# A change to a kernel

A Trainium2 kernel in raw Bass. Each change is traced through the code before it is run; then its result is given, and at the end why.

## The inputs

The reference program's inputs, by name, type and shape:

~~~text
x: float32 [16, 256, 512]
ctx_1024: float32 [16, 256, 256]
fside_BxSx2_0: float32 [16, 256, 2]
g_xattn: float32 [1]
g_ffn: float32 [1]
L0_xattn_Wq: float32 [512, 512]
L0_xattn_Wkv: float32 [256, 1024]
L0_xattn_Wout: float32 [512, 512]
L0_xattn_bout: float32 [512]
L0_ffn_gate_w: float32 [512, 8]
L0_ffn_up_w: float32 [512, 2048]
L0_ffn_down_w: float32 [2048, 512]
L0_ffn_expert_weight: float32 [512, 512]
L0_ffn_ln_gamma: float32 [512]
L0_ffn_ln_beta: float32 [512]
~~~

## The kernel

This version passes the check below. Parts that the changes do not touch are left out, as marked.

~~~python
from contextlib import ExitStack
import numpy as np
import concourse.bass as bass
from concourse import mybir
from concourse.alu_op_type import AluOpType as ALU
F32 = mybir.dt.float32
F32R = mybir.dt.float32r
ACT = mybir.ActivationFunctionType
AX = mybir.AxisListType
P = 128
B, S, D = 16, 256, 512
CD = 256
NH, HD = 32, 16
INTER, NEXP = 2048, 8
EPS = 1e-5
ROPE_BASE = 10000.0
POS = 2
HALF = HD // POS // 2
ANG = POS * HALF
TT = S // P
KC = D // P
CC = CD // P
NT = B * TT
STEPS = NH // 2
GROUPS = NH // 4
SCALE = 1.0 / float(np.sqrt(HD))
MC = INTER // P
BLK = 512
NB = B * S // BLK
UT = BLK // P
INC = 16
Q_PARTS = (0, 1, 0)
K_PARTS = (0, 0, 1)
ROWS_A = 3 * HD
ROWS_B = ROWS_A + 2
STACK_DMAS = len(Q_PARTS) * 2
HALF_ROWS = P // 2
PAIR = P // (4 * HD)
PASSES = ((0, 0), (1, 0), (0, 1))
DELAY = 3
SCHEDULE = {
# ... lines 42 to 58 left out
BANK = {
# ... lines 60 to 63 left out
LAG = {
# ... lines 65 to 67 left out
}
OPENING = (
    ("X0", 0), ("K0", 0), ("Q0", 0), ("X1", 0), ("kT0", 0), ("K1", 0), ("Q1", 0),
    ("X0", 1), ("qT0", 0), ("K0", 1), ("kT1", 0), ("qT1", 0), ("Q0", 1),
    ("X1", 1), ("kT0", 1), ("K1", 1), ("Q1", 1), ("kT1", 1), ("qT0", 1), ("qT1", 1),
)
FIRST = {0: ("V1",), 2: ("V0",), 11: ("m0",)}
ORDER = {bank: [x for s in sorted(SCHEDULE) for x in SCHEDULE[s] if x[-1] != "<" and BANK[x] == bank]
         for bank in "PMT"}
CUT = [x[:-1] for names in SCHEDULE.values() for x in names if x[-1] == "<"]
TWO_STEP = ("X0", "X1", "qT0", "qT1", "kT0", "kT1", "aT0", "aT1", "m0", "m1")
ROPES = ("K0", "Q0", "K1", "Q1")
A_JOBS = ("a00", "a10", "a01", "a11")
X_AT = (6, 8, 10, 12)
LOOP_FROM = 2
def live(name, i):
    return not isinstance(i, int) or (2 if LAG[name] == 2 else 0) <= i + LAG[name] < B
def names_at(i, s):
    return FIRST.get(s, ()) if isinstance(i, int) and i == -1 else SCHEDULE[s]
def opened(name, b):
    return isinstance(b, int) and (name, b) in OPENING
def first_maxima(b, u):
    return isinstance(b, int) and b == 0 and u < STEPS - DELAY
def before(names, i):
    if isinstance(i, int):
        return sum(live(x, j) for j in range(-2, i) for x in names)
    return before(names, LOOP_FROM) + len(names) * (i - LOOP_FROM)
def number(name, b, two_step=False):
    i = b - LAG[name]
    names = [x for x in ORDER[BANK[name]] if not two_step or x in TWO_STEP]
    return before(names, i) + sum(live(x, i) for x in names[:names.index(name) + 1])
def total(bank):
    return sum(B - (2 if LAG[x] == 2 else 0) for x in ORDER[bank])
def some(count):
    return not isinstance(count, int) or count > 0
def within(b):
    return not isinstance(b, int) or 0 <= b < B
def flamingo_gated(nc, x, ctxT, posT, g_x, g_f, wq, wkv, wout, bout, gate, up, down, wexp, gamma, beta, out):
# ... lines 106 to 108 left out
    x1_d = nc.dram_tensor("x1_scratch", [NT, P, D], F32, kind="Internal").ap()
    with ExitStack() as stack:
        def sem(name):
            return stack.enter_context(nc.semaphore(name))
        def bank(name, shape):
            return stack.enter_context(nc.psum_tensor(name, shape, F32))
# ... lines 115 to 121 left out
        opening_banks = [pP[:, :], pM[:, :], pT[:, :], pA[:, 0, :], pA[:, 1, :], pB[:, 0, :], pB[:, 1, :]]
# ... lines 123 to 126 left out
        def keep(name, shape, dt=F32):
            return stack.enter_context(nc.sbuf_tensor(name, shape, dt))
        ident = keep("ident", [P, P])
# ... lines 130 to 138 left out
        def sb1(name, shape, dt=F32):
            return first.enter_context(nc.sbuf_tensor(name, shape, dt))
# ... lines 141 to 143 left out
        st_q, st_k = [None, None], [None, None]
        st_q[0] = sb1("stq0", [P, STEPS, S], F32R)
        st_k[0] = sb1("stk0", [P, STEPS, S], F32R)
        qT = [sb1(f"qT{i}", [P, KC, S], F32R) for i in range(2)]
        kT = [sb1(f"kT{i}", [P, KC, S], F32R) for i in range(2)]
        ctx_raw = sb1("ctx_raw", [P, CC, S])
        ctx_s = [[sb1(f"ctx{i}{j}", [P, CC, S], F32R) for j in range(2)] for i in range(2)]
        xin = [sb1(f"xin{i}", [P, D]) for i in range(2)]
        xn = sb1("xn", [P, D])
        xnT = [sb1(f"xnT{i}", [P, KC, P], F32R) for i in range(2)]
        rot_q0 = sb1("rot_q0", [P, D])
        rot_k = sb1("rot_k", [P, D])
        rot2 = sb1("rot2", [P, D])
        mT = [sb1(f"mT{i}", [NH // 2, S], F32R) for i in range(2)]
        rot_q1 = sb1("rot_q1", [P, D])
        st_q[1] = sb1("stq1", [P, STEPS, S], F32R)
        st_k[1] = sb1("stk1", [P, STEPS, S], F32R)
        probs = sb1("probs", [P, 4, 2, TT, S])
        v_s = [sb1(f"v{i}", [P, TT, NH, HD + 1]) for i in range(2)]
        wo_s = [sb1(f"wo{i}", [P, KC, D], F32R) for i in range(2)]
        av_s = sb1("av_s", [P, GROUPS, S])
# ... lines 165 to 171 left out
        sin_t = sb1("sin_t", [P, NT, 2, ANG, PAIR])
        rot = {"Q0": rot_q0, "Q1": rot_q1, "K0": rot_k, "K1": rot_k}
        ones = st_q[1][:, 0, :].bitcast(F32)
        raw1 = [probs[:, k // 2, k % 2, :, :].rearrange("p t s -> p (t s)") for k in range(8)]
        raw1 += [attn[0][:], attn[1][:], xres[0][:], xres[1][:]]
        rot_k1 = raw1[0]
        def rot_of(name, b):
            return rot_k1 if opened(name, b) and name == "K1" else rot[name][:]
        pos_s = av_s[:, 0, 0:NT * POS].rearrange("p (n a) -> p n a", a=POS)
        ang = av_s[:, 1, 0:NT * ANG].rearrange("p (n a j) -> p n a j", a=POS, j=HALF)
        turns = av_s[:, 2, 0:NT * ANG].rearrange("p (n a j) -> p n a j", a=POS, j=HALF)
        sin_a = av_s[:, 3, 0:NT * ANG].rearrange("p (n k) -> p n k", k=ANG)
        cos_a = av_s[:, 4, 0:NT * ANG].rearrange("p (n k) -> p n k", k=ANG)
        first.close()
        second = ExitStack()
        def sb2(name, shape, dt=F32):
            return second.enter_context(nc.sbuf_tensor(name, shape, dt))
# ... lines 189 to 238 left out
        xn_made = sem("xn_made")
        p_done = sem("p_done")
        p_taken = sem("p_taken")
        p_hi = sem("p_hi")
        roped = sem("roped")
        st_in = {x: [sem(f"st_in_{x}{h}") for h in range(2)] for x in "qk"}
        a_done = sem("a_done")
        max_done = sem("max_done")
        m_done = sem("m_done")
        m_taken = sem("m_taken")
        m_hi = sem("m_hi")
        m_in = sem("m_in")
        b_done = sem("b_done")
# ... lines 252 to 296 left out
            chunks.append((wkv[c * P:(c + 1) * P, D:2 * D], wv_s, c))
        for c in range(KC):
            chunks.append((wout[c * P:(c + 1) * P, :], wo_s, c))
        assert len(chunks) == W1
        EARLY = CC + KC
        split_before = {"Q0": KC - 2, "V1": EARLY - 2, "O0": W1 - CC - 2}
        def done_of(name, b):
            if opened(name, b):
                return o_done, OPENING.index((name, b)) + 1
            return done[BANK[name]], number(name, b)
        def taken_of(name, b):
            if opened(name, b):
                return o_taken, OPENING.index((name, b)) + 1
            return taken[BANK[name]], number(name, b)
# ... lines 311 to 324 left out
        def planned(plan, i, s):
            return plan.get((i, s)) if isinstance(i, int) else None
        def w_at(m):
            return ffn_chunks[ahead_w + 3 * m:ahead_w + 3 * (m + 1)]
        def ffn_chunk(key):
            kind, m = key
            if kind == "up":
                return up_d[:, :, m * P:(m + 1) * P], [w[:, :, m * P:(m + 1) * P] for w in up_s]
            if kind == "dn":
                return down[m * P:(m + 1) * P, :], [w[:, m, :] for w in dn_s]
            return wexp[m * P:(m + 1) * P, :], [w[:, m, :] for w in ex_s]
        def raw2(k, key):
            r = y_s[:, k % 4, :]
            return r.rearrange("p (c n) -> p c n", c=KC) if key[0] == "up" else r
        def alone(eng):
            eng.sem_inc(passed, 1)
        block = stack.enter_context(nc.Block())
        def phase1(eng, iteration, ahead=0):
            for i in range(-1, 2):
                iteration(i, i)
            with eng.Fori(0, (B - 4) // 2 - ahead) as trip:
                iteration(2 * trip + 2, 0)
                iteration(2 * trip + 3, 1)
            for i in range(B - 2 - 2 * ahead, B + 1):
                iteration(i, i)
        @block.sync
        def _(sp):
            def load_x(b, t):
                n = b * TT + t
                if some(n - 1):
                    sp.wait_ge(xn_made, n - 1)
                alone(sp)
                sp.dma_start(xin[t][:], xt_d[n]).then_inc(x_in[t], INC)
            def load_ctx(b):
                if some(b):
                    sp.wait_ge(ctx_split, 2 * b)
                alone(sp)
                sp.dma_start(ctx_raw[:], ctx_d[b]).then_inc(ctx_in, INC)
            def load_stack(b, par, half, x):
                if some((b - 2) * STEPS + 8 * (half + 1)):
                    sp.wait_ge(b_done, (b - 2) * STEPS + 8 * (half + 1))
                    alone(sp)
                slots = slice(8 * half, 8 * half + 8)
                dst, src, parts = (st_q[par], qT, Q_PARTS) if x == "q" else (st_k[par], kT, K_PARTS)
                sp.wait_ge(*taken_of(x + "T1", b))
                alone(sp)
                for r, part in enumerate(parts):
                    for q in range(2):
                        row, low = 64 * q + r, HALF_ROWS * half + PAIR * HD * q
                        sp.dma_start(dst[row:row + ROWS_A - r:len(parts), slots, :].rearrange("d (l c) s -> d l (c s)", c=KC).bitcast(F32),
                                     src[part][low:low + PAIR * HD, :, :].rearrange("p c s -> p (c s)").bitcast(F32)
                                     ).then_inc(st_in[x][half], INC)
            def load_max(b, par, half):
                sp.wait_ge(taken[BANK[f"m{half}"]], number(f"m{half}", b))
                for part in range(2):
                    for q in range(2):
                        row = 64 * q + ROWS_A + part
                        sp.dma_start(st_q[par][row:row + 1, 8 * half:8 * half + 8, :].bitcast(F32),
                                     mT[part][q:NH // 2:2, :].bitcast(F32)).then_inc(m_in, INC)
            def store_x1(b, t):
                sp.wait_ge(taken[BANK[f"O{t}"]], number(f"O{t}", b))
                alone(sp)
                sp.dma_start(x1_d[b * TT + t], xres[t][:]).then_inc(x1_out[t], INC)
            def iteration(i, par):
# ... lines 389 to 397 left out
                if within(bt):
                    for t in range(TT):
# ... lines 400 to 402 left out
                        if isinstance(bt, int) and bt == 0:
                            sp.wait_ge(w_lo, W1 - CC - 2)
                        alone(sp)
                        sp.dma_start(xres[t][:], xt_d[n]).then_inc(res_in[t], INC)
# ... lines 407 to 431 left out
            def load_raw(low, high):
                for k in range(low, high):
                    sp.dma_start(raw1[k], chunks[k][0]).then_inc(w_raw[k], INC)
            def load_fx(n):
                if some(n):
                    sp.wait_ge(x_done, x_job(n - 1) + 1)
                alone(sp)
                sp.dma_start(fx[:], x1_d[n]).then_inc(fx_in, INC)
            def x_job(n):
                return (UT + 2) * (n // UT) + n % UT
            def load_w(key):
                k = chunk_no[key]
                if k >= W1 + 4:
                    sp.wait_ge(f_lo, k - W1 - 3)
                sp.dma_start(raw2(k, key), ffn_chunk(key)[0]).then_inc(f_raw[k % 4], INC)
            def first_loads():
                sp.wait_ge(b_done, STEPS * (B - 1))
                sp.wait_ge(roped, len(ROPES) * B)
                sp.wait_ge(taken[BANK["qT1"]], number("qT1", B - 1))
                for x in "qk":
                    for half in range(2):
                        sp.wait_ge(st_in[x][half], STACK_DMAS * INC * B)
                sp.wait_ge(taken[BANK["V0"]], number("V0", B - 1))
                for t in range(TT):
                    sp.wait_ge(x1_out[t], INC * (BLK // S))
                sp.dma_start(g_gamma[:], gamma.partition_broadcast(P)).then_inc(f_small, INC)
                sp.dma_start(g_beta[:], beta.partition_broadcast(P)).then_inc(f_small, INC)
                sp.dma_start(gt_raw[:], gate.rearrange("(c p) e -> p c e", p=P)).then_inc(f_small, INC)
# ... lines 460 to 476 left out
            sp.dma_start(g_att[:], g_x.partition_broadcast(P)).then_inc(small_in, INC)
            sp.dma_start(g_ffn[:], g_f.partition_broadcast(P)).then_inc(small_in, INC)
            sp.dma_start(gbout[:], bout.partition_broadcast(P)).then_inc(small_in, INC)
            load_raw(EARLY, W1)
            load_x(1, 1)
            sp.wait_ge(k_ones, 4 * INC)
            for x in "kq":
                for half in range(2):
                    load_stack(0, 0, half, x)
            load_x(2, 0)
            load_x(2, 1)
            load_ctx(2)
            for x in "kq":
                for half in range(2):
                    load_stack(1, 1, half, x)
            load_max(0, 0, 0)
            phase1(sp, iteration, ahead=1)
            for t in range(TT):
                sp.wait_ge(x1_out[t], INC * B)
            def next_fx(j, u):
                sp.wait_ge(x_done, (UT + 2) * (j + 1) + u if u else (UT + 2) * (j + 1))
                alone(sp)
                sp.dma_start(fx[:], x1_d[(j + 1) * UT + u]).then_inc(fx_in, INC)
# ... lines 500 to 531 left out
        def _(pool):
            nc.gpsimd.memset(ident[:], 0.0).then_inc(ident_made, 1)
            nc.gpsimd.memset(neg_half[:], -0.5)
            for i in range(2):
                last = nc.gpsimd.memset(v_s[i][:, :, :, HD:HD + 1], 1.0)
            last.then_inc(consts_made, 1)
            nc.gpsimd.memset(ones, 1.0).then_inc(ones_made, 1)
            pool.wait_ge(ident_made, 1)
            nc.gpsimd.affine_select(out=ident[:], in_=ident[:], compare_op=ALU.not_equal, fill=1.0, base=0,
                                    pattern=[[-1, P]], channel_multiplier=1).then_inc(ident_made, 1)
            def inv_std(count):
                pool.wait_ge(mv_made, count)
                if some(count - 1):
                    pool.wait_ge(rstd_made, count - 1)
                alone(pool)
                nc.gpsimd.tensor_scalar_add(var_eps[:], meanvar[:, 1:2], EPS).then_inc(ve_made, 1)
                pool.wait_ge(ve_made, count)
                nc.gpsimd.tensor_tensor(rstd[:], var_eps[:], neg_half[:], ALU.pow).then_inc(rstd_made, 1)
            def rope_sum(b, name):
                pool.wait_ge(*taken_of(name, b))
                t1 = rot_of(name, b)
                nc.gpsimd.tensor_tensor(t1, t1, rot2[:], ALU.add).then_inc(roped, 1)
            def split_ctx(b, par):
                pool.wait_ge(ctx_in, INC * (b + 1))
                hi, lo = ctx_s[par]
                if some(b - 1):
                    pool.wait_ge(done[BANK["V0"]], number("V0", b - 2))
                alone(pool)
                nc.gpsimd.tensor_copy(hi[:], ctx_raw[:]).then_inc(ctx_split, 1)
                pool.wait_ge(ctx_split, 2 * b + 1)
                nc.gpsimd.tensor_tensor(lo[:], ctx_raw[:], hi[:].bitcast(F32), ALU.subtract).then_inc(ctx_split, 1)
            def iteration(i, par):
                b2, bt = i + 2, i - 1
# ... lines 565 to 568 left out
                if within(bt):
                    if isinstance(i, int) and bt == 0:
                        pool.wait_ge(bias_made, 1)
                    for t in range(TT):
                        pool.wait_ge(res_in[t], INC * (bt + 1))
                        nc.gpsimd.tensor_tensor(xres[t][:], xres[t][:], gbout[:], ALU.add).then_inc(res_made, 1)
                if prepares:
                    for name in ROPES[1:]:
# ... lines 577 to 580 left out
                if isinstance(i, int) and i == B - 1:
                    for u in range(UT):
                        inv_std(NT + u + 1)
            def split_weights(low, high):
                for k in range(low, high):
                    pool.wait_ge(w_hi, k + 1)
                    _, dst, c = chunks[k]
                    nc.gpsimd.tensor_tensor(dst[1][:, c, :], raw1[k], dst[0][:, c, :].bitcast(F32),
                                            ALU.subtract).then_inc(w_lo, 1)
            inv_std(1)
            split_ctx(0, 0)
            inv_std(2)
            split_weights(CC + 2, EARLY)
            rope_sum(0, "K0")
            split_ctx(1, 1)
            rope_sum(0, "Q0")
            inv_std(3)
            rope_sum(0, "K1")
            rope_sum(0, "Q1")
# ... lines 600 to 605 left out
            phase1(pool, iteration, ahead=1)
            def ffn_inv_std(count):
                inv_std(NT + count)
            def for_output(j, u, count):
                r = fres[u % 2]
                pool.wait_ge(fres_in[u % 2], INC * (2 * j + u // 2 + 1))
                nc.gpsimd.tensor_tensor(r[:], r[:], g_beta[:], ALU.add).then_inc(fres_made, 1)
                ffn_inv_std(count)
            pool.wait_ge(gb_made, 2)
            def fblock(j, first_block=False, last=False):
                done = 2 * UT * j
                if not first_block:
                    for u in range(UT):
                        for_output(j - 1, u, done + u + 1)
                if not last:
                    for u in range(UT):
                        ffn_inv_std(done + UT + u + 1)
# ... lines 623 to 630 left out
        def _(act):
            def round_weights(low, high):
                for k in range(low, high):
                    act.wait_ge(w_raw[k], INC)
                    nc.scalar.copy(chunks[k][1][0][:, chunks[k][2], :], raw1[k]).then_inc(w_hi, 1)
            def later_setup():
                act.wait_ge(small_in, INC * 3)
                nc.scalar.activation(g_att[:], g_att[:], ACT.Tanh).then_inc(gates_made, 1)
                nc.scalar.activation(g_ffn[:], g_ffn[:], ACT.Tanh).then_inc(gates_made, 1)
            def job(name, i, par):
                if not live(name, i) or (name not in TWO_STEP and name[0] != "V"):
                    return
                b, par, bank = i + LAG[name], (par + LAG[name]) % 2, BANK[name]
                psum = {"P": pP, "M": pM, "T": pT}[bank]
                evacuate(name, b, par, psum[:, :], taken[bank] if name[0] == "V" else hi_made[bank])
            def evacuate(name, b, par, psum, made):
                t = int(name[-1])
                act.wait_ge(*done_of(name, b))
                turned_psum = psum.rearrange("p (c s) -> p c s", c=KC)
                cut = slice(t * P, (t + 1) * P)
                if name[0] == "V":
                    if some(b - 1):
                        act.wait_ge(av_done, GROUPS * (b - 1))
                    nc.scalar.copy(v_s[par][:, t, :, 0:HD],
                                   psum.rearrange("p (h e) -> p h e", h=NH)).then_inc(made, 1)
                elif name[0] == "m":
                    if some(2 * b + t):
                        act.wait_ge(m_in, 4 * INC * (2 * b + t))
                    nc.scalar.copy(mT[0][:], psum[0:NH // 2, 0:S]).then_inc(made, 1)
                elif name[0] == "X":
                    nc.scalar.copy(xnT[0][:], turned_psum).then_inc(made, 1)
                elif name[0] == "a":
                    nc.scalar.copy(aT[0][:], turned_psum).then_inc(made, 1)
                else:
                    if some(b) and t == 0:
                        for half in range(2):
                            act.wait_ge(st_in[name[0]][half], STACK_DMAS * INC * b)
                            alone(act)
                    if name[0] == "q":
                        nc.scalar.mul(qT[0][:, :, cut], turned_psum, SCALE).then_inc(made, 1)
                    else:
                        nc.scalar.copy(kT[0][:, :, cut], turned_psum).then_inc(made, 1)
            def take_av(b, g):
                act.wait_ge(av_done, GROUPS * b + g + 1)
                if some(b):
                    freed = "a10" if g < GROUPS // 2 else "a11"
                    act.wait_ge(done[BANK[freed]], number(freed, b - 1))
                nc.scalar.copy(av_s[:, g, :], pO[:, 0:S]).then_inc(av_taken, 1)
            def split(key):
                k = chunk_no[key]
                act.wait_ge(f_raw[k % 4], INC * ((k - W1) // 4 + 1))
                nc.scalar.copy(ffn_chunk(key)[1][0], raw2(k, key)).then_inc(w_hi, 1)
            def turned(j, par, u):
                act.wait_ge(x_done, (UT + 2) * j + u + 1)
                src = pX0 if isinstance(j, int) and j == 0 else pX
                nc.scalar.copy(fT[par][0][:, :, u * P:(u + 1) * P],
                               src.rearrange("p (c s) -> p c s", c=KC)).then_inc(x_hi, 1)
            def iteration(i, par):
                for s in range(STEPS):
                    for name in names_at(i, s - 1) if s else names_at(i - 1, STEPS - 1):
                        if name[-1] != "<":
                            job(name, i if s else i - 1, par if s else par + 1)
                    if within(i):
                        if isinstance(i, int) and i == 0 and s == 0:
                            act.wait_ge(w_lo, W1 - CC - 2)
                        act.wait_ge(b_done, STEPS * i + s + 1)
                        if some(GROUPS * i + s // 2 - 1):
                            act.wait_ge(av_done, GROUPS * i + s // 2 - 1)
                        nc.scalar.activation(probs[:, s % 4, :, :, :].rearrange("p a b s -> p a (b s)"),
                                             pB[:, :, :], ACT.Exp).then_inc(exp_done, 1)
                    if s % 2 == 0 and s and within(i):
                        take_av(i, s // 2 - 1)
# ... lines 703 to 710 left out
                if isinstance(i, int) and i == B - 1:
                    act.wait_ge(f_small, 3 * INC)
                    nc.scalar.copy(gt_s[:, :, 0:NEXP], gt_raw[:]).then_inc(gt_hi, 1)
            act.wait_ge(consts_made, 1)
            nc.scalar.activation(warm[:], neg_half[:], ACT.Sin)
            round_weights(0, CC)
            for n, (name, b) in enumerate(OPENING):
                if name in TWO_STEP:
                    evacuate(name, b, b, opening_banks[n % len(opening_banks)], o_hi)
                if n == 0:
                    round_weights(CC, CC + 2)
                    angle, turn = (a.rearrange("p n a j -> p n (a j)").unsqueeze(3).to_broadcast([P, NT, ANG, PAIR])
                                   for a in (ang, turns))
                    act.wait_ge(setup, 8)
                    for side, sign in enumerate((-1.0, 1.0)):
                        nc.scalar.activation(cos_t[:, :, side, :, :], turn, ACT.Sin)
                        nc.scalar.activation(sin_t[:, :, side, :, :], angle, ACT.Sin, scale=sign).then_inc(tables, 1)
                    round_weights(CC + 2, EARLY)
                if (name, b) == ("kT0", 0):
                    round_weights(EARLY, W1)
            later_setup()
            phase1(act, iteration)
            for t in range(TT):
                act.wait_ge(x1_out[t], INC * B)
            def fblock(j, par, first_block=False, last=False):
                for m in range(MC):
# ... lines 737 to 747 left out
                    if m == 1:
                        act.wait_ge(x_done, (UT + 2) * j + UT + 1)
                        nc.scalar.copy(gl, pX[0:2 * NEXP, :]).then_inc(x_taken, 1)
                    if not last and m in X_AT:
                        turned(j + 1, (par + 1) % 2, X_AT.index(m))
# ... lines 753 to 757 left out
            def expert_out(j, par, u):
                act.wait_ge(e_done, UT * j + u + 1)
                act.wait_ge(route_made, j + 1)
                if isinstance(j, int) and j == 0:
                    act.wait_ge(f_lo, len(ffn_chunks))
                else:
                    act.wait_ge(out_out[u], INC * j)
                nc.scalar.activation(y_s[:, u, :], pE, ACT.Copy,
                                     scale=route[par % 2][:, u:u + 1]).then_inc(e_taken, 1)
# ... lines 767 to 772 left out
        def _(pe):
            pe.wait_ge(ident_made, 2)
            pe.wait_ge(o_zeroed, 1)
            pe.wait_ge(consts_made, 1)
            def product(dst, lhs, rhs, chunks_, half=None):
                low = chunks_ // 2 if half == 1 else 0
                high = chunks_ // 2 if half == 0 else chunks_
                for c in range(low, high):
                    for a, w in PASSES:
                        last = nc.tensor.matmul(dst, lhs(a, c), rhs(w, c), start=(c == 0 and (a, w) == PASSES[0]),
                                                stop=(c == chunks_ - 1 and (a, w) == PASSES[-1]))
                return last
            def turn(dst, src):
                for c in range(KC):
                    last = nc.tensor.transpose(dst[:, c * P:(c + 1) * P], src(c), ident[:])
                return last
# ... lines 789 to 796 left out
                        pe.wait_ge(w_lo, split_before[name])
                    if some(number(name, b) - 1):
                        pe.wait_ge(taken[bank], number(name, b) - 1)
                last = compute(name, b, par, psum[:, :], half)
                if half != 0:
                    last.then_inc(done[bank], 1)
            def opening():
                banks = len(opening_banks)
                for n, (name, b) in enumerate(OPENING):
                    if (name, b) == ("K0", 0):
                        pe.wait_ge(wk_lo, CC)
                    if (name, b) == ("Q0", 0):
                        pe.wait_ge(wk_lo, CC + 2)
                        pe.wait_ge(w_lo, split_before["Q0"])
                    if n >= banks:
                        pe.wait_ge(o_taken, n - banks + 1)
                    if name[0] == "Q":
                        pe.wait_ge(*taken_of("X" + name[-1], b))
                    compute(name, b, b, opening_banks[n % banks]).then_inc(o_done, 1)
                pe.wait_ge(o_taken, len(OPENING))
            def compute(name, b, par, psum, half=None):
                t = int(name[-1])
                if name[0] == "X":
                    pe.wait_ge(xn_made, TT * b + t + 1)
                    last = turn(psum, lambda c: xn[:, c * P:(c + 1) * P])
                elif name[0] == "Q":
                    last = product(psum, lambda a, c: xnT[a][:, c, :], lambda w, c: wq_s[w][:, c, :], KC, half)
                elif name[0] == "K":
                    pe.wait_ge(ctx_split, 2 * b + 2)
                    last = product(psum, lambda a, c: ctx_s[par][a][:, c, t * P:(t + 1) * P],
                                   lambda w, c: wk_s[w][:, c, :], CC, half)
                elif name[0] == "V":
                    last = product(psum, lambda a, c: ctx_s[par][a][:, c, t * P:(t + 1) * P],
                                   lambda w, c: wv_s[w][:, c, :], CC, half)
                elif name[0] == "O":
                    last = product(psum, lambda a, c: aT[a][:, c, :], lambda w, c: wo_s[w][:, c, :], KC, half)
                elif name[0] in "qk":
                    rope = name[0].upper() + name[-1]
                    pe.wait_ge(roped, len(ROPES) * b + ROPES.index(rope) + 1)
                    last = turn(psum, lambda c: rot_of(rope, b)[:, c * P:(c + 1) * P])
                elif name[0] == "m":
                    pe.wait_ge(max_done, STEPS * b + 8 * (t + 1))
                    for u in range(TT):
                        last = nc.tensor.transpose(psum[0:NH // 2, u * P:(u + 1) * P],
                                                   mneg[par][:, u, t * 16:(t + 1) * 16], ident[:])
                elif name[:2] == "aT":
                    last = turn(psum, lambda c: attn[t][:, c * P:(c + 1) * P])
                else:
                    u = int(name[1])
                    pe.wait_ge(av_taken, GROUPS * b + GROUPS // 2 * (t + 1))
                    last = turn(psum, lambda c: av_s[:, GROUPS // 2 * t + c, u * P:(u + 1) * P])
                return last
            def logits_a(b, par, s):
                if s % 8 == 0:
                    for x in "kq":
                        pe.wait_ge(st_in[x][s // 8], INC * STACK_DMAS * (b + 1))
                        alone(pe)
                two = first_maxima(b, s)
                if some(STEPS * b + s - (1 if two else 0)):
                    pe.wait_ge(max_done, STEPS * b + s - (1 if two else 0))
                psum = pB if two and s % 2 else pA
                for t in range(TT):
                    for q in range(2):
                        rows = slice(64 * q, 64 * q + ROWS_A)
                        last = nc.tensor.matmul(psum[:, q, t * S:(t + 1) * S], st_q[par][rows, s, t * P:(t + 1) * P],
                                                st_k[par][rows, s, :], start=True, stop=True)
                last.then_inc(a_done, 1)
            def logits_b(b, par, s):
                if s % 8 == 0:
                    pe.wait_ge(m_in, 4 * INC * (2 * b + s // 8 + 1))
                if some(STEPS * b + s):
                    pe.wait_ge(exp_done, STEPS * b + s)
                for t in range(TT):
                    for q in range(2):
                        rows = slice(64 * q, 64 * q + ROWS_B)
                        last = nc.tensor.matmul(pB[:, q, t * S:(t + 1) * S], st_k[par][rows, s, t * P:(t + 1) * P],
                                                st_q[par][rows, s, :], start=True, stop=True)
                last.then_inc(b_done, 1)
            def times_v(b, par, g):
                pe.wait_ge(exp_done, STEPS * b + 2 * g + 2)
                if g == 0:
                    pe.wait_ge(taken[BANK["V0"]], number("V0", b))
                if some(GROUPS * b + g):
                    pe.wait_ge(av_taken, GROUPS * b + g)
                for t in range(TT):
                    for j in range(4):
                        last = nc.tensor.matmul(pO[32 * j:32 * j + HD + 1, 0:S], v_s[par][:, t, 4 * g + j, :],
                                                probs[:, (2 * g + j // 2) % 4, j % 2, t, :],
                                                start=(t == 0), stop=(t == TT - 1))
                last.then_inc(av_done, 1)
            def turned(j, u):
                n = UT * j + u
                pe.wait_ge(fxn_made, n + 1)
                start = isinstance(j, int) and j == 0
                if start and u == 0:
                    pe.wait_ge(p_taken, total("P"))
                if some((UT + 2) * j + u):
                    pe.wait_ge(x_taken, (UT + 2) * j + u)
                turn(pX0 if start else pX, lambda c: fx[:, c * P:(c + 1) * P]).then_inc(x_done, 1)
# ... lines 896 to 913 left out
            def routing(j, par):
                pe.wait_ge(x_taken, (UT + 2) * j + UT)
                for c in range(KC):
                    for w in range(2):
                        last = nc.tensor.matmul(pX[0:2 * NEXP, :], gt_s[:, c, :], fT[par][w][:, c, :],
                                                start=(c == 0 and w == 0), stop=(c == KC - 1 and w == 1))
                last.then_inc(x_done, 1)
            def routing_turned(j):
                pe.wait_ge(x_taken, (UT + 2) * j + UT + 1)
                alone(pe)
                for u in range(UT):
                    last = nc.tensor.transpose(pX[:, 2 * u * NEXP:2 * (u + 1) * NEXP], gl[:, u * P:(u + 1) * P],
                                               ident[0:2 * NEXP, 0:2 * NEXP])
                last.then_inc(x_done, 1)
            def hidden(j, par, m, first_block):
                a = MC * j + m
                if some(a - 1):
                    pe.wait_ge(relu_made, a - 1)
                if m == 0:
                    pe.wait_ge(x_taken, (UT + 2) * j + UT)
                if first_block:
                    pe.wait_ge(f_lo, chunk_no["up", m] - W1 + 1)
                product(pU[m % 2], lambda x_, c: up_s[x_][:, c, m * P:(m + 1) * P],
                        lambda w, c: fT[par][w][:, c, :], KC).then_inc(u_done, 1)
# ... lines 938 to 952 left out
            def expert(j, par, u, first_block):
                if first_block:
                    pe.wait_ge(f_lo, chunk_no["ex", KC - 1] - W1 + 1)
                if first_block and u == 0:
                    pe.wait_ge(t_taken, total("T"))
                if some(UT * j + u):
                    pe.wait_ge(e_taken, UT * j + u)
                product(pE, lambda a, c: fT[par][a][:, c, u * P:(u + 1) * P], lambda w, c: ex_s[w][:, c, :],
                        KC).then_inc(e_done, 1)
# ... lines 962 to 983 left out
        def _(dve):
            nc.vector.memset(pO[:, :], 0.0).then_inc(o_zeroed, 1)
            def split_weights(low, high):
                for k in range(low, high):
                    dve.wait_ge(w_hi, k + 1)
                    _, dst, c = chunks[k]
                    nc.vector.tensor_tensor(dst[1][:, c, :], raw1[k], dst[0][:, c, :].bitcast(F32),
                                            ALU.subtract).then_inc(wk_lo, 1)
            def angles():
                dve.wait_ge(pos_in, INC)
                for j in range(HALF):
                    freq = float(np.float32(ROPE_BASE ** (-j / HALF)))
                    last = nc.vector.tensor_scalar(ang[:, :, :, j], pos_s, freq, None, ALU.mult)
                last.then_inc(setup, 1)
# ... lines 998 to 1015 left out
            def mean_var(src, count):
                if some(count - 1):
                    dve.wait_ge(mv_made, count - 1)
                nc.vector.bn_stats(stats[:], src).then_inc(st_made, 1)
                dve.wait_ge(st_made, count)
                if some(count - 1):
                    dve.wait_ge(rstd_made, count - 1)
                alone(dve)
                nc.vector.bn_aggr(meanvar[:], stats[:]).then_inc(mv_made, 1)
            def normalise(dst, src, count):
                dve.wait_ge(rstd_made, count)
                return nc.vector.tensor_scalar(dst, src, meanvar[:, 0:1], rstd[:, 0:1], ALU.subtract, ALU.mult)
            def job(name, i):
                if not live(name, i) or name[0] == "V":
                    return
                b, bank = i + LAG[name], BANK[name]
                psum = {"P": pP, "M": pM, "T": pT}[bank]
                if name in TWO_STEP:
                    dve.wait_ge(hi_made[bank], number(name, b, two_step=True))
                else:
                    dve.wait_ge(done[bank], number(name, b))
                evacuate(name, b, psum[:, :], taken[bank])
            def evacuate(name, b, psum, freed):
                turned_psum = psum.rearrange("p (c s) -> p c s", c=KC)
                t = int(name[-1])
                cut = slice(t * P, (t + 1) * P)
                n = TT * b + t
                if name[0] == "X":
                    nc.vector.tensor_tensor(xnT[1][:], turned_psum, xnT[0][:].bitcast(F32),
                                            ALU.subtract).then_inc(freed, 1)
                elif name[0] in "qk":
                    src, scale = (qT, SCALE) if name[0] == "q" else (kT, 1.0)
                    nc.vector.scalar_tensor_tensor(src[1][:, :, cut], turned_psum, scale,
                                                   src[0][:, :, cut].bitcast(F32),
                                                   ALU.mult, ALU.subtract).then_inc(freed, 1)
                elif name[0] in "QK":
                    r = ROPES.index(name)
                    xv = psum.rearrange("p (h w e) -> p h w e", w=2, e=ANG * PAIR)
                    def table(a):
                        return a[:, bass.ds(n, 1), :, :, :].rearrange("p n w k l -> p n w (k l)").to_broadcast(xv.shape)
                    def view(a):
                        return a.rearrange("p (h w e) -> p h w e", w=2, e=ANG * PAIR)
                    nc.vector.tensor_tensor(view(rot_of(name, b)), xv, table(cos_t), ALU.mult)
                    if some(len(ROPES) * b + r):
                        dve.wait_ge(roped, len(ROPES) * b + r)
                    nc.vector.tensor_tensor(view(rot2[:]), xv[:, :, ::-1, :], table(sin_t),
                                            ALU.mult).then_inc(freed, 1)
                elif name[0] == "m":
                    nc.vector.tensor_tensor(mT[1][:], psum[0:NH // 2, 0:S], mT[0][:].bitcast(F32),
                                            ALU.subtract).then_inc(freed, 1)
                elif name[:2] == "aT":
                    nc.vector.tensor_tensor(aT[1][:], turned_psum, aT[0][:].bitcast(F32),
                                            ALU.subtract).then_inc(freed, 1)
                elif name[0] == "O":
                    dve.wait_ge(res_made, n + 1)
                    nc.vector.scalar_tensor_tensor(xres[t][:], psum, g_att[:, 0:1], xres[t][:],
                                                   ALU.mult, ALU.add).then_inc(freed, 1)
                else:
                    u = int(name[1])
                    heads = psum.rearrange("p (h e) -> p h e", e=32)
                    c = len(A_JOBS) * b + A_JOBS.index(name)
                    r = rden[A_JOBS.index(name) % 2]
                    nc.vector.reciprocal(r[:], heads[:, :, HD]).then_inc(rd_made, 1)
                    dve.wait_ge(rd_made, c + 1)
                    nc.vector.tensor_tensor(
                        attn[u][:, t * D // 2:(t + 1) * D // 2].rearrange("p (h e) -> p h e", e=HD),
                        heads[:, :, 0:HD], r[:].unsqueeze(2).to_broadcast([P, NH // 2, HD]),
                        ALU.mult).then_inc(freed, 1)
            def split(key):
                k = chunk_no[key]
                dve.wait_ge(w_hi, k + 1)
                hi, lo = ffn_chunk(key)[1]
                nc.vector.tensor_tensor(lo, raw2(k, key), hi.bitcast(F32), ALU.subtract).then_inc(f_lo, 1)
            def norm_in(n, count):
                dve.wait_ge(fx_in, INC * (n + 1))
                mean_var(fx[:], NT + count)
                normalise(fx[:], fx[:], NT + count).then_inc(fxn_made, 1)
            def turned(j, par, u):
                dve.wait_ge(x_hi, UT * j + u + 1)
                cut = slice(u * P, (u + 1) * P)
                src = pX0 if isinstance(j, int) and j == 0 else pX
                nc.vector.tensor_tensor(fT[par][1][:, :, cut], src.rearrange("p (c s) -> p c s", c=KC),
                                        fT[par][0][:, :, cut].bitcast(F32), ALU.subtract).then_inc(x_taken, 1)
            def scale_affine():
                dve.wait_ge(f_small, 3 * INC)
                nc.vector.tensor_scalar(g_gamma[:], g_gamma[:], g_ffn[:, 0:1], None, ALU.mult).then_inc(gb_made, 1)
                nc.vector.tensor_scalar(g_beta[:], g_beta[:], g_ffn[:, 0:1], None, ALU.mult).then_inc(gb_made, 1)
                dve.wait_ge(gt_hi, 1)
                nc.vector.tensor_tensor(gt_s[:, :, NEXP:2 * NEXP], gt_raw[:], gt_s[:, :, 0:NEXP].bitcast(F32),
                                        ALU.subtract).then_inc(gt_lo, 1)
            def ln_statistics(b, t):
                dve.wait_ge(x_in[t], INC * (b + 1))
                mean_var(xin[t][:], TT * b + t + 1)
            def ln_apply(b, t):
                if some(TT * b + t):
                    freed, of = ("X0", b) if t else ("X1", b - 1)
                    dve.wait_ge(*done_of(freed, of))
                normalise(xn[:], xin[t][:], TT * b + t + 1).then_inc(xn_made, 1)
            def maxima(b, par, u):
                dve.wait_ge(a_done, STEPS * b + u + 1)
                psum = pB if first_maxima(b, u) and u % 2 else pA
                nc.vector.tensor_reduce(
                    mneg[par][:, :, 2 * u:2 * u + 2].rearrange("p t q -> p q t"),
                    psum[:, :, :].rearrange("p q (t k) -> p q t k", t=TT), AX.X, ALU.max,
                    negate=True).then_inc(max_done, 1)
# ... lines 1121 to 1182 left out
            def sum_y(j, tiles=range(UT)):
                for u in tiles:
                    dve.wait_ge(tile_done, UT * j + u + 1)
                    dve.wait_ge(e_taken, UT * j + u + 1)
                    nc.vector.tensor_tensor(y_s[:, u, :], acc[u], y_s[:, u, :], ALU.add).then_inc(y_made, 1)
# ... lines 1188 to 1242 left out
def kernel(**inputs):
# ... lines 1244 to 1246 left out
    def by_slot(w):
        w = w.reshape(w.shape[0], 2, PAIR, KC, 2, HD // 2, 2)
        return w.transpose(0, 3, 1, 4, 6, 5, 2).reshape(w.shape[0], D)
# ... lines 1250 to 1270 left out
    args = [nc.dram_tensor(k, v.shape, mybir.dt.from_np(v.dtype), kind="ExternalInput").ap()
            for k, v in arrays.items()]
    out = nc.dram_tensor("out", (B, S, D), F32, kind="ExternalOutput").ap()
# ... lines 1274 to 1277 left out
~~~

## The check

Each version is built for the chip and then run in the instruction-level simulator with its race detector on. The run must end, and the outputs must be finite and agree with the reference within bounds. A version can fail by a data race, a semaphore race, a deadlock, NaN or inf, wrong values, a read of memory that it has not written, or a refusal by the build. The simulator fills memory that was never written with NaN and refuses most reads of bytes that still belong to an earlier tile.

## Change 1, to the kernel above

~~~diff
--- before.py
+++ after.py
@@ -71,6 +71,7 @@
     ("X0", 1), ("qT0", 0), ("K0", 1), ("kT1", 0), ("qT1", 0), ("Q0", 1),
     ("X1", 1), ("kT0", 1), ("K1", 1), ("Q1", 1), ("kT1", 1), ("qT0", 1), ("qT1", 1),
 )
+AWAKE = {("X0", 0): 22, ("K0", 0): 28, ("Q0", 0): 8}
 FIRST = {0: ("V1",), 2: ("V0",), 11: ("m0",)}
 ORDER = {bank: [x for s in sorted(SCHEDULE) for x in SCHEDULE[s] if x[-1] != "<" and BANK[x] == bank]
          for bank in "PMT"}
@@ -153,7 +154,7 @@
         xnT = [sb1(f"xnT{i}", [P, KC, P], F32R) for i in range(2)]
         rot_q0 = sb1("rot_q0", [P, D])
         rot_k = sb1("rot_k", [P, D])
-        rot2 = sb1("rot2", [P, D])
+        rot2 = [sb1(f"rot2{i}", [P, D]) for i in range(2)]
         mT = [sb1(f"mT{i}", [NH // 2, S], F32R) for i in range(2)]
         rot_q1 = sb1("rot_q1", [P, D])
         st_q[1] = sb1("stq1", [P, STEPS, S], F32R)
@@ -177,6 +178,12 @@
         rot_k1 = raw1[0]
         def rot_of(name, b):
             return rot_k1 if opened(name, b) and name == "K1" else rot[name][:]
+        k1T = [probs[:, 1 + k, :, :, :].rearrange("p q t s -> p (q t) s").bitcast(F32R) for k in range(2)]
+        q1T = [av_s[:, KC * k:KC * (k + 1), :].bitcast(F32R) for k in range(2)]
+        def turned_tiles(x, b):
+            if opened(x + "T1", b) and b == 1:
+                return q1T if x == "q" else k1T
+            return [a[:] for a in (qT if x == "q" else kT)]
         pos_s = av_s[:, 0, 0:NT * POS].rearrange("p (n a) -> p n a", a=POS)
         ang = av_s[:, 1, 0:NT * ANG].rearrange("p (n a j) -> p n a j", a=POS, j=HALF)
         turns = av_s[:, 2, 0:NT * ANG].rearrange("p (n a j) -> p n a j", a=POS, j=HALF)
@@ -365,7 +372,7 @@
                     sp.wait_ge(b_done, (b - 2) * STEPS + 8 * (half + 1))
                     alone(sp)
                 slots = slice(8 * half, 8 * half + 8)
-                dst, src, parts = (st_q[par], qT, Q_PARTS) if x == "q" else (st_k[par], kT, K_PARTS)
+                dst, parts, src = ((st_q[par], Q_PARTS) if x == "q" else (st_k[par], K_PARTS)) + (turned_tiles(x, b),)
                 sp.wait_ge(*taken_of(x + "T1", b))
                 alone(sp)
                 for r, part in enumerate(parts):
@@ -480,14 +487,14 @@
             load_raw(EARLY, W1)
             load_x(1, 1)
             sp.wait_ge(k_ones, 4 * INC)
-            for x in "kq":
-                for half in range(2):
+            for half in range(2):
+                for x in "kq":
                     load_stack(0, 0, half, x)
             load_x(2, 0)
             load_x(2, 1)
             load_ctx(2)
-            for x in "kq":
-                for half in range(2):
+            for half in range(2):
+                for x in "kq":
                     load_stack(1, 1, half, x)
             load_max(0, 0, 0)
             phase1(sp, iteration, ahead=1)
@@ -550,7 +557,7 @@
             def rope_sum(b, name):
                 pool.wait_ge(*taken_of(name, b))
                 t1 = rot_of(name, b)
-                nc.gpsimd.tensor_tensor(t1, t1, rot2[:], ALU.add).then_inc(roped, 1)
+                nc.gpsimd.tensor_tensor(t1, t1, rot2[ROPES.index(name) % 2][:], ALU.add).then_inc(roped, 1)
             def split_ctx(b, par):
                 pool.wait_ge(ctx_in, INC * (b + 1))
                 hi, lo = ctx_s[par]
@@ -589,8 +596,8 @@
                                             ALU.subtract).then_inc(w_lo, 1)
             inv_std(1)
             split_ctx(0, 0)
+            split_weights(CC + 2, EARLY)
             inv_std(2)
-            split_weights(CC + 2, EARLY)
             rope_sum(0, "K0")
             split_ctx(1, 1)
             rope_sum(0, "Q0")
@@ -662,14 +669,15 @@
                 elif name[0] == "a":
                     nc.scalar.copy(aT[0][:], turned_psum).then_inc(made, 1)
                 else:
-                    if some(b) and t == 0:
+                    if some(b) and t == 0 and not opened(name, b):
                         for half in range(2):
                             act.wait_ge(st_in[name[0]][half], STACK_DMAS * INC * b)
                             alone(act)
+                    hi = turned_tiles(name[0], b)[0]
                     if name[0] == "q":
-                        nc.scalar.mul(qT[0][:, :, cut], turned_psum, SCALE).then_inc(made, 1)
+                        nc.scalar.mul(hi[:, :, cut], turned_psum, SCALE).then_inc(made, 1)
                     else:
-                        nc.scalar.copy(kT[0][:, :, cut], turned_psum).then_inc(made, 1)
+                        nc.scalar.copy(hi[:, :, cut], turned_psum).then_inc(made, 1)
             def take_av(b, g):
                 act.wait_ge(av_done, GROUPS * b + g + 1)
                 if some(b):
@@ -693,6 +701,9 @@
                     if within(i):
                         if isinstance(i, int) and i == 0 and s == 0:
                             act.wait_ge(w_lo, W1 - CC - 2)
+                            for x in "kq":
+                                for half in range(2):
+                                    act.wait_ge(st_in[x][half], 2 * STACK_DMAS * INC)
                         act.wait_ge(b_done, STEPS * i + s + 1)
                         if some(GROUPS * i + s // 2 - 1):
                             act.wait_ge(av_done, GROUPS * i + s // 2 - 1)
@@ -718,14 +729,13 @@
                 if name in TWO_STEP:
                     evacuate(name, b, b, opening_banks[n % len(opening_banks)], o_hi)
                 if n == 0:
-                    round_weights(CC, CC + 2)
+                    round_weights(CC, EARLY)
                     angle, turn = (a.rearrange("p n a j -> p n (a j)").unsqueeze(3).to_broadcast([P, NT, ANG, PAIR])
                                    for a in (ang, turns))
                     act.wait_ge(setup, 8)
                     for side, sign in enumerate((-1.0, 1.0)):
                         nc.scalar.activation(cos_t[:, :, side, :, :], turn, ACT.Sin)
                         nc.scalar.activation(sin_t[:, :, side, :, :], angle, ACT.Sin, scale=sign).then_inc(tables, 1)
-                    round_weights(CC + 2, EARLY)
                 if (name, b) == ("kT0", 0):
                     round_weights(EARLY, W1)
             later_setup()
@@ -800,9 +810,13 @@
                 last = compute(name, b, par, psum[:, :], half)
                 if half != 0:
                     last.then_inc(done[bank], 1)
+            def keep_awake(count):
+                for _ in range(count):
+                    nc.tensor.transpose(opening_banks[-1][:, 0:P], ident[:], ident[:])
             def opening():
                 banks = len(opening_banks)
                 for n, (name, b) in enumerate(OPENING):
+                    keep_awake(AWAKE.get((name, b), 0))
                     if (name, b) == ("K0", 0):
                         pe.wait_ge(wk_lo, CC)
                     if (name, b) == ("Q0", 0):
@@ -1044,9 +1058,9 @@
                     nc.vector.tensor_tensor(xnT[1][:], turned_psum, xnT[0][:].bitcast(F32),
                                             ALU.subtract).then_inc(freed, 1)
                 elif name[0] in "qk":
-                    src, scale = (qT, SCALE) if name[0] == "q" else (kT, 1.0)
-                    nc.vector.scalar_tensor_tensor(src[1][:, :, cut], turned_psum, scale,
-                                                   src[0][:, :, cut].bitcast(F32),
+                    hi, lo = turned_tiles(name[0], b)
+                    nc.vector.scalar_tensor_tensor(lo[:, :, cut], turned_psum, SCALE if name[0] == "q" else 1.0,
+                                                   hi[:, :, cut].bitcast(F32),
                                                    ALU.mult, ALU.subtract).then_inc(freed, 1)
                 elif name[0] in "QK":
                     r = ROPES.index(name)
@@ -1056,9 +1070,9 @@
                     def view(a):
                         return a.rearrange("p (h w e) -> p h w e", w=2, e=ANG * PAIR)
                     nc.vector.tensor_tensor(view(rot_of(name, b)), xv, table(cos_t), ALU.mult)
-                    if some(len(ROPES) * b + r):
-                        dve.wait_ge(roped, len(ROPES) * b + r)
-                    nc.vector.tensor_tensor(view(rot2[:]), xv[:, :, ::-1, :], table(sin_t),
+                    if some(len(ROPES) * b + r - 1):
+                        dve.wait_ge(roped, len(ROPES) * b + r - 1)
+                    nc.vector.tensor_tensor(view(rot2[r % 2][:]), xv[:, :, ::-1, :], table(sin_t),
                                             ALU.mult).then_inc(freed, 1)
                 elif name[0] == "m":
                     nc.vector.tensor_tensor(mT[1][:], psum[0:NH // 2, 0:S], mT[0][:].bitcast(F32),
~~~

### Trace

1. Hunks, in order.
- `AWAKE`: counts of extra PE work before X0, K0, Q0 of batch 0.
- `rot2` becomes two `[P, D]` tiles.
- `k1T` aliases `probs[:, 1]` and `probs[:, 2]`. `q1T` aliases `av_s[:, 0:4]` and `av_s[:, 4:8]`. `turned_tiles` returns them for batch 1.
- `load_stack` takes its source from `turned_tiles`. The SP preamble now goes half by half.
- `rope_sum` reads `rot2[index % 2]`.
- Pool does `split_weights(CC + 2, EARLY)` before `inv_std(2)`.
- ACT evacuation skips its `st_in` wait for opened jobs and writes `hi`.
- ACT at i = 0, s = 0 waits all four `st_in` at 2*STACK_DMAS*INC.
- ACT rounds chunks 2..5 together.
- `keep_awake` transposes `ident` into `opening_banks[-1]`.
- DVE low halves go to `lo`. The `roped` wait drops by one.

2. `AWAKE`. `opening_banks[-1]` is `pB[:, 1, :]`. The three keys stand at n = 0, 1, 2; that bank's first real job is n = 6 (`("Q1", 0)`). PE waits `ident_made` 2 first, and the output is 128 fp32 columns in one bank. No engine reads it before n = 6, whose first matmul has `start=True`. The Trainium skill, on the tensor engine, says matmuls complete in program order, so the dummy writes precede that job. Harmless.

3. `rot2`. Ropes count c = 4b + r and the slot is r % 2, so c and c-2 share a slot. DVE waits `roped >= 4b + r - 1`, which says ropes 0..c-2 are summed. For c = 0 and 1 there is no wait, and both slots are fresh; c = 2 waits 1, c = 3 waits 2, and c = 4 (K0 of batch 1) waits 3, so K1's sum from slot 0 is done. Pool uses the same parity through `ROPES.index`. Correct slots.
The weaker wait also touches `rot_k`, written before it. In the opening, K0 of batch 1 (n = 9) writes `rot_k`, whose reader kT0 of batch 0 is n = 4; `done_of` gives `o_done` 10, after that turn. K1 uses `rot_k1` there: reader kT1 at n = 10, next writer n = 15. The steady order is in omitted SCHEDULE lines. Growth is 2 KiB; the total cannot be formed, and the second-phase layout is omitted.

4. `k1T` against the raw weights. `raw1[2..5]` are `probs[1]` and `probs[2]`, the wq chunks. ACT writes `k1T[0]` at kT0 of batch 1 (n = 14). Have the subtractions read those chunks by then? PE waits `wk_lo, CC + 2` and `w_lo, split_before["Q0"]` (2) before Q0 at n = 2, and ACT waits `o_done` 15 before writing. All four chunks are finished with. DVE's low half follows ACT's high half. `rot_k1` is in `probs[0]`, disjoint.

5. `q1T` against the angle scratch. `ang` and `turns` sit in `av_s[1]` and `av_s[2]`. ACT's Sin reads come earlier in its FIFO, and the waits on `tables` belong to lines partly not printed. `ang`, `turns` belong to setup, which ACT awaits with `setup, 8`. qT0 of batch 1 is n = 18, far later. No conflict found in the printed lines.

6. Reuse of the aliases. Exp s = 0 writes `probs[0]`, s = 1 writes `probs[1]`, and `take_av(0, 0)` writes `av_s[0]`. Before all of them ACT waits each `st_in` at 2*6*16 = 192. Load 2 cannot add early: it waits `b_done` 8, which needs exp 7, behind this wait. So 192 means loads 0 and 1 both landed, and the source DMAs are finished.
Batch 2 of kT is not opened, so it still waits 96*2 before `kT[0]` is overwritten. The data side holds.

7. Pool and ACT order. Pool's earlier split waits `w_hi` 5 and 6. ACT gives them after X0 of batch 0, which needs only `inv_std(1)`, already issued. `round_weights(CC, EARLY)` waits only on `w_raw`. No cycle appears.

8. The removed wait. The old ACT line, for kT0 and qT0 of batch 1, was `act.wait_ge(st_in[name[0]][half], STACK_DMAS * INC * b)`: 96 on each half. It protected `qT`/`kT`, now unneeded. What else went with it? Load 1 waits `taken_of(x + "T1", 1)`, that is `o_taken` 18 for k (n = 17) or 20 for q (n = 19). Correcting the indices: counting OPENING from zero gives X0 0, K0 1, Q0 2, X1 3, kT0 4, K1 5, Q1 6, X0' 7, qT0 8, K0' 9, kT1 10, qT1 11, Q0' 12, X1' 13, kT0' 14, K1' 15, Q1' 16, kT1' 17, qT0' 18, qT1' 19. So the thresholds are 18 and 20. Formerly kT1' and qT1' came behind ACT's waits, so every increment of load 1 followed all 96 of load 0.

9. Is that order still made elsewhere? SP's path: `load_stack(0, 0, half, x)` for four pairs, then `load_x(2, 0)` and `load_x(2, 1)` wait `xn_made` 3 and 4, `load_ctx(2)` waits `ctx_split` 4. Load 1's first guard is `(1 - 2) * 16 + 8 * (half + 1)`, equal to -8 or 0, so `some` is false and no `b_done` wait is made. Then only `o_taken`. None of these depends on `st_in`.
The chain behind `o_taken` 20 is X, K, Q, ropes, turns and evacuations, and with `not opened(name, b)` no printed opening job waits `st_in`.
Could PE have passed its own wait first? `logits_a(0, 0, 0)` waits `st_in[x][0] >= INC * STACK_DMAS * 1` = 96. The printed `opening()` issues no logits, and its last line is `pe.wait_ge(o_taken, len(OPENING))`, that is 20. Load 1 needs at most 20 too. So SP may issue load 1 before PE reaches 96, and before load 0 has landed.

10. Consequence. `st_in["k"][0]` gets 6 DMAs of 16 from load 0 and 6 from load 1 with no wait between. A value of 96 may be, for example, 90 from load 0 and 6 from load 1. The Trainium skill on DMA states that completion is not FIFO per issuing engine, and that two DMAs in flight sharing one semaphore can let a wait pass before the first has landed. The same holds for half 1, whose 96 is awaited at s = 8. If the value is mixed, PE reads rows of `st_k[0]` still being written. Putting the halves first does not order it: each `st_in[x][half]` still receives both loads.

11. Remaining places. Operands are legal: DVE and ACT read PSUM and write SBUF, Pool stays in SBUF, and the views `"p q t s -> p (q t) s"` are contiguous. Symbolic b makes `opened` false, so the loop uses `qT` and `kT`. Nothing unwritten is read: hi, then lo, then the DMA after T1.

12. Weighing. The data reuse is closed by the 192 wait; the unordered increments on `st_in` are not closed by any printed line, and the missing order exists whatever the timing. The semaphore fault comes before the data race that follows from it. The forecast is a semaphore race at PE's 96 wait on `st_in`. Some chance of passing remains if omitted lines order load 1 behind load 0.

Verdict before the run: it fails with a semaphore race (chance of passing: 21 in 100).

### Result

The version failed with a semaphore race.

~~~text
SemaphoreRace: SP (I-132) increments semaphore 151:st_in_k0 from 96 to 112 and is not ordered after PE (I-3588)'s wait for it >= 96, which can be met by SP (I-91) (incremented it to 16), SP (I-92) (incremented it to 32), SP (I-93) (incremented it to 48), SP (I-94) (incremented it to 64), SP (I-95) (incremented it to 80), SP (I-96) (incremented it to 96) and also by SP (I-92) (incremented it to 32), SP (I-93) (incremented it to 48), SP (I-94) (incremented it to 64), SP (I-95) (incremented it to 80), SP (I-96) (incremented it to 96) and this update: on hardware the wait may pass after either.
~~~

## Trying a fix

Steps 8 to 10 already found this fault. SP (I-91) to (I-96) are load 0's six increments of st_in_k0 up to 96; SP (I-132) is load 1's first, to 112, unordered behind PE (I-3588)'s wait. Load 1 must follow load 0's landing, per half; `load_stack` serves all four.

~~~diff
--- before.py
+++ after.py
@@ -374,4 +374,7 @@
                 slots = slice(8 * half, 8 * half + 8)
                 dst, parts, src = ((st_q[par], Q_PARTS) if x == "q" else (st_k[par], K_PARTS)) + (turned_tiles(x, b),)
+                if opened(x + "T1", b) and b > 0:
+                    sp.wait_ge(st_in[x][half], STACK_DMAS * INC * b)
+                    alone(sp)
                 sp.wait_ge(*taken_of(x + "T1", b))
                 alone(sp)
~~~

SP now sees 96 on the same semaphore before load 1 adds to it, so load 1's increments follow every increment that PE's wait counts. Load 0 is issued earlier and needs nothing from load 1, so no cycle arises. Load 2 stays behind `b_done` 8 or 16 and thus ACT's wait at 192. The second tiles and aliases keep their readers. The main risk is a hidden second fault in left-out lines, such as an access to the borrowed `probs` or `av_s`. Chance of passing: 82 in 100.

The patched version passed the check.

The run confirms that the patched version passes the check; it was not run on a chip, and no hunk was tested alone. The patch cures the fault: SP issues load 1 of each `x` and half only after that pair's load 0 has landed, so no count can be mixed. It gives up the overlap of those two loads, and SP's later work waits with them. A separate semaphore per `x` and half for load 1, at `.then_inc(st_in[x][half], INC)` and its waits, should keep the overlap.

## Why change 1 failed

The rule, for a semaphore that only DMAs raise: an increment that a wait for at least a count did not count must be ordered after that wait, or after the increments that it did count. Before the change ACT's wait at kT0 and qT0 of batch 1 gave the second order, because `taken_of(x + "T1", b)` stood behind it. The condition `and not opened(name, b)` dropped it.

A chip could be harmed (not run): the Trainium skill's DMA page says two in-flight DMAs sharing a semaphore can let a wait pass on stale data.

The trace in hindsight. The forecast was right, by the true cause. Steps 8 to 10 decided it.

Step 7 is false in "needs only `inv_std(1)`": X0 also stands behind PE's `ident_made` 2, `o_zeroed` 1 and `consts_made` 1. Pool issues its part of those earlier, so the absence of a cycle there still stands. Step 10's "with no wait between" is true only of waits on `st_in`: SP does wait `xn_made`, `ctx_split` and `o_taken` between the two loads, as step 9 says, and none of these orders load 1 behind load 0.

Steps 3 and 5 rested partly on left-out lines, the SCHEDULE and the angle setup; the patched version leaves both uses unchanged and the check did not object. The data race that step 12 expects to follow was not reported; the patched version removes its cause.

To carry over. When a change drops a wait, for example because its buffer is no longer reused, check whether that wait also ordered later increments of a semaphore. On a semaphore that only DMAs raise, they must stay behind each wait for a lower count, or behind the increments that such a wait counts.
